# A change to a kernel

A Trainium2 kernel in raw Bass. Each change is traced through the code before it is run; then its result is given, and at the end why.

## The inputs

The reference program's inputs, by name, type and shape:

~~~text
dense_ctx: float32 [2048, 16]
ids: int32 [2048, 16]
tbl_0: float32 [1000, 256]
tbl_1: float32 [1250, 256]
tbl_2: float32 [1000, 256]
tbl_3: float32 [12500, 256]
tbl_4: float32 [1000, 256]
tbl_5: float32 [1250, 256]
tbl_6: float32 [1250, 256]
tbl_7: float32 [12500, 256]
tbl_8: float32 [1000, 256]
tbl_9: float32 [12500, 256]
tbl_10: float32 [12500, 256]
tbl_11: float32 [12500, 256]
tbl_12: float32 [1250, 256]
tbl_13: float32 [1250, 256]
tbl_14: float32 [12500, 256]
tbl_15: float32 [1250, 256]
W_top1: float32 [64, 512]
b_top1: float32 [512]
W_top2: float32 [512, 256]
b_top2: float32 [256]
W_top3: float32 [256, 1]
L0_rec_Ws: float32 [3, 16, 256]
L0_rec_bs: float32 [3, 16]
~~~

## The kernel

This version passes the check below. Parts that the changes do not touch are left out, as marked.

~~~python
from contextlib import ExitStack
import numpy as np
import concourse.bass as bass
from concourse import mybir
F32 = mybir.dt.float32
I32 = mybir.dt.int32
U32 = mybir.dt.uint32
ALU = mybir.AluOpType
ACT = mybir.ActivationFunctionType
P = 128
NF = 16
E = 256
HALVES = 2
NL = 3
NQ = 4
QF = NF // NQ
GROUPS = 4
GR = P // GROUPS
BANK = 512
BLOCK = QF * QF * P
UNITS = ((1, 0), (2, 0), (2, 1), (3, 0), (3, 1), (3, 2))
NU = len(UNITS)
PARTS = ("u0", "u1", "u2", "sq", "u3", "u4", "u5", "i0", "i1")
PAIRS = (("u0", "u1"), ("u2", "sq"), ("u3", "u4"), ("u5",), ("i0", "i1"))
LAST_PARTS = ("u0", "u1", "u2", "sq", "u3", "i0", "u4", "i1", "u5")
LAST_PAIRS = (("u0", "u1"), ("u2", "sq"), ("u3", "u4"), ("i0", "i1"), ("u5",))
NPARTS, NPAIRS = len(PARTS), len(PAIRS)
TILES = NQ * HALVES
TBANK = {(0, 0): 2, (0, 1): 2, (1, 0): 2, (1, 1): 0, (2, 0): 1, (2, 1): 2, (3, 0): 0, (3, 1): 1}
TFORMER = {(0, 0): (2, 1), (0, 1): (0, 0), (1, 0): (0, 1), (1, 1): (3, 0),
           (2, 0): (3, 1), (2, 1): (1, 0), (3, 0): (1, 1), (3, 1): (2, 0)}
FIRST_TBANK = TBANK | {(0, 0): 0, (0, 1): 1}
FIRST_TFORMER = {(1, 1): (0, 0), (2, 0): (0, 1), (2, 1): (1, 0), (3, 0): (1, 1), (3, 1): (2, 0)}
FIRST_READ = (1, 0)
WARM = {"first": 28, "second": 22, "tail": 10, "end": 8}
PROD_RING = 3
INTRA = 6
VECTOR_INNER = (1,)
PIECES = 2
OP = NF // PIECES
SLICES = 4
TURN = ("feat", "mlp_a", "mlp_b", "yt", "mlp_c")
MLP_SLOTS = ("mlp_a", "mlp_b", "mlp_c")
MLP_GROUP = 4
MLP_STEPS = 7
TAIL_GROUPS = (3, 1)
LAST_OP = 4
TAIL_MOVERS = (("scalar",) * 6 + ("vector",),
               ("scalar", "vector", "scalar", "vector", "scalar", "vector", "scalar"))
VECTOR_SUMS = {(2, 1): 4, (2, 2): 8, (1, 1): 7, (1, 2): 6}
def build(nc, tables, ids, w0t, w12t, bias0, bias12, dense, w1, b1, w2, b2, w3,
          identity, sel0, fold, y_out):
    NB = ids.shape[1] // NF
    H1, H2 = w1.shape[1], w2.shape[2]
    M1, M2 = H1 // P, H2 // P
    KH = w1.shape[0]
    ND = dense.shape[0]
    NT = NB // MLP_GROUP - 1
    LAST = NB - 1
    MC = MLP_GROUP * P
    with ExitStack() as ctx:
        def sb(name, shape, dt=F32):
            return ctx.enter_context(nc.sbuf_tensor(name, shape, dt))
        def ps(name, shape):
            return ctx.enter_context(nc.psum_tensor(name, shape, F32))
        def sem(name):
            return ctx.enter_context(nc.semaphore(name))
        x_rows = sb("x_rows", [P, 2, NF, E])
# ... lines 69 to 77 left out
        outer = sb("outer", [P, PIECES, OP, NF * NF])
        feat = sb("feat", [KH, NB * P])
        h1 = sb("h1", [P, M1, MC])
        h2 = sb("h2", [P, M2, MC])
# ... lines 82 to 95 left out
        w3_sb = sb("w3_sb", [P, M2])
        t_ps = ps("t_ps", [P, 3, QF, P])
        z_ps = ps("z_ps", [P, 2, BANK])
        y_ps = ps("y_ps", [P, QF, GROUPS, 2, NF])
        turn_ps = ps("turn_ps", [P, BANK])
        zs_ps = ps("zs_ps", [P, BANK])
        ident_loaded = sem("ident_loaded")
# ... lines 103 to 129 left out
        vector_moved = sem("vector_moved")
        turn_ready = sem("turn_ready")
        turn_moved = sem("turn_moved")
        tail_ready = sem("tail_ready")
        tail_moved = sem("tail_moved")
        stored = sem("stored")
        SETUP_LOADS = 6
        MLP_LOADS = 6
        GATHER = 16 * QF
        block = ctx.enter_context(nc.Block())
        def tile(b, q, half):
            return TILES * b + HALVES * q + half
        def pairs_of(b):
            return LAST_PAIRS if b == LAST else PAIRS
        def part(b, name):
            return NPARTS * b + (LAST_PARTS if b == LAST else PARTS).index(name)
        def tbank(b, q, half):
            return (FIRST_TBANK if b == 0 else TBANK)[q, half]
        def copies(b, q, half):
            return tile(b, q, 1 - half if (b, q) == (0, FIRST_READ[0]) else half) + 1
        def weights_of(names):
            return 1 if "sq" in names else 3 - len(names) if len(names) == 1 else 0
        def pair_no(b, k):
            return NPAIRS * b + k
        def product(b, u, half):
            return HALVES * (NU * b + u) + half
        def last_unit():
            return x_rows[:, (LAST - 1) % 2, :, :].rearrange("p (h f) e -> p h (f e)", h=HALVES)
        def unit_part(m):
            return part(m // NU, f"u{m % NU}")
        def vector_sums(b, layer):
            return VECTOR_SUMS.get((NB - b, layer), 0)
        def z_count(b, layer):
            n = 2 * NF * b + NF * layer
            return n - vector_count(b, layer)
        def vector_count(b, layer):
            return sum(n for (back, at), n in VECTOR_SUMS.items() if (NB - back, at) <= (b, layer))
        def slices(b, layer):
            return SLICES if (b, layer) < (LAST - 1, 2) else 0
        def op(b):
            return LAST_OP if b == LAST else OP
        def vector_channels(b):
            return NF - LAST_OP if b == LAST else NF
        def piece(b, layer, o):
            return 2 * PIECES * b + vector_channels(b) // op(b) * (layer - 1) + o // op(b)
        def mlp_slot(frame, kind):
            t, at = divmod(frame - MLP_GROUP - 1, MLP_GROUP)
            s = MLP_SLOTS.index(kind)
            if t < 0 or frame > LAST:
                return None
            if kind == "mlp_c":
                done = t if frame == LAST else t - 1
                return (done, M1 + M2, range(M2)) if done >= 0 and (at == 0 or frame == LAST) else None
            if at < 2:
                return t, 2 * at + s, range(1)
            if frame == LAST:
                return t, M1 + s, range(M1)
            return t, M1 + at - 2, range(M1 // 2 * s, M1 // 2 * (s + 1))
        def ends_step(frame, kind):
            at = mlp_slot(frame, kind)
            return at is not None and at[2].stop in (1, M2 if at[1] == M1 + M2 else M1)
        def has_turn(frame, kind):
            if kind == "feat":
                return 0 <= frame - 2 < NB
            if kind in MLP_SLOTS:
                return ends_step(frame, kind)
            return frame < NB
        def turn(frame, kind):
            before = sum(has_turn(f, k) for f in range(frame) for k in TURN)
            return before + sum(has_turn(frame, k) for k in TURN[:TURN.index(kind)])
        def mlp_turn(t, i):
            for frame in range(NB):
                for kind in MLP_SLOTS:
                    if ends_step(frame, kind) and mlp_slot(frame, kind)[:2] == (t, i):
                        return turn(frame, kind)
        def tail_moves(g, i, engine):
            return sum(TAIL_MOVERS[at // MLP_STEPS][at % MLP_STEPS] == engine for at in range(MLP_STEPS * g + i))
        def wait_tail_moved(waiter, g, i):
            engine = TAIL_MOVERS[g][i]
            moved = {"scalar": tail_moved, "vector": vector_moved}[engine]
            waiter.wait_ge(moved, tail_moves(g, i + 1, engine))
        def tail_bank(g, i):
            lo, hi = tail_columns(g)
            n = hi - lo
            if i == M1 + M2:
                at = 0 if g == 0 else MC - n
                return t_ps[0:1, 2, :, :].rearrange("p f s -> p (f s)")[:, at:at + n]
            if g == 0 and i < 3:
                return t_ps[:, i, :, :].rearrange("p f s -> p (f s)")[:, 0:n]
            if g == 0:
                return (z_ps[:, 0, 0:n], z_ps[:, 1, 0:n], zs_ps[:, 0:n])[i - 3]
            if i < 2:
                return t_ps[:, i, :, :].rearrange("p f s -> p (f s)")[:, 0:n]
            return (z_ps[:, 0, 0:n], z_ps[:, 1, 0:n], zs_ps[:, 0:n], turn_ps[:, 0:n])[i - 2]
        def tail_columns(g):
            first = sum(TAIL_GROUPS[:g]) * P
            return first, first + TAIL_GROUPS[g] * P
        @block.sync
        def _(sp):
            sp.dma_start(ids_sb[:, 0:NF], ids[:, 0:NF]).then_inc(ids_first, 16)
            sp.dma_start(ident[:, :], identity).then_inc(ident_loaded, 16)
            sp.wait_ge(gathered[0][0], GATHER)
            sp.dma_start(ids_sb[:, NF:], ids[:, NF:]).then_inc(ids_loaded, 16)
            sp.dma_start(w0_sb[:, :, :, :], w0t).then_inc(setup_loaded, 16)
            sp.dma_start(bias0_sb[:, :], bias0).then_inc(setup_loaded, 16)
            sp.dma_start(sel0_sb[:, :, :], sel0).then_inc(setup_loaded, 16)
            sp.dma_start(w12_sb[:, :, :], w12t).then_inc(setup_loaded, 16)
            sp.dma_start(bias12_sb[:, :, :], bias12).then_inc(setup_loaded, 16)
            sp.dma_start(fold_sb[:, :], fold).then_inc(setup_loaded, 16)
            sp.wait_ge(gathered[0][NQ - 1], GATHER)
            sp.dma_start(feat[KH - ND:KH, :], dense).then_inc(mlp_loaded, 16)
            sp.dma_start(w1_sb[:, :], w1).then_inc(mlp_loaded, 16)
            sp.dma_start(b1_sb[:, :], b1).then_inc(mlp_loaded, 16)
            sp.dma_start(w2_sb[:, :, :], w2).then_inc(mlp_loaded, 16)
            sp.dma_start(b2_sb[:, :], b2).then_inc(mlp_loaded, 16)
            sp.dma_start(w3_sb[:, :], w3).then_inc(mlp_loaded, 16)
            for t in range(NT):
                sp.wait_ge(turn_moved, mlp_turn(t, MLP_STEPS - 1) + 1)
                sp.dma_start(y_out[:, t * MC:(t + 1) * MC], y_row[:, :]).then_inc(stored, 16)
            for g in range(len(TAIL_GROUPS)):
                lo, hi = tail_columns(g)
                wait_tail_moved(sp, g, MLP_STEPS - 1)
                sp.dma_start(y_out[:, NT * MC + lo:NT * MC + hi], y_row[:, lo:hi]).then_inc(stored, 16)
            sp.wait_ge(stored, 16 * (NT + len(TAIL_GROUPS)))
        @block.gpsimd
        def _(pool):
            def gather(b, first, last):
                if not b < NB:
                    return
                par = b % 2
                for f in range(first, last):
                    if b >= 2 and (f == first or f % QF == 0):
                        pool.wait_ge(transposed, tile(b - 2, f // QF, 1) + 1)
                    pool.indirect_dma_start(
                        out=x_rows[:, par, f, :], out_offset=None, in_=tables[f],
                        in_offset=bass.IndirectOffsetOnAxis(ap=ids_sb[:, NF * b + f:NF * b + f + 1].bitcast(U32), axis=0),
                    ).then_inc(gathered[par][f // QF], 16)
            def inner_pairs(b, pair, apart):
                pool.wait_ge(copied, tile(b, 2 * pair + 1, 1) + 1)
                pool.wait_ge(contracted, part(b - 1, f"i{pair}") + 1)
                x = xt[:, b % 2, :, 2 * pair * QF:(2 * pair + 2) * QF, :].rearrange("p h (q i) s -> p h q (i s)", i=QF)
                q = 1 if pair == 0 and b in VECTOR_INNER else 0
                for d in apart:
                    at = sum(QF - nearer for nearer in range(1, d)) * P
                    n = (QF - d) * P
                    pool.tensor_tensor(intra[:, pair, :, q:, at:at + n], x[:, :, q:, 0:n],
                                       x[:, :, q:, d * P:d * P + n], ALU.mult).then_inc(intra_done, 1)
            def multiply_last_unit(half):
                q, r = UNITS[NU - 1]
                pool.wait_ge(copied, tile(LAST, q, half) + 1)
                pool.wait_ge(transposed, tile(LAST - 1, NQ - 1, 1) + 1)
                pool.tensor_tensor(
                    last_unit()[:, half, :].rearrange("p (f g s) -> p f g s", f=QF, g=QF),
                    xt[:, LAST % 2, half, q * QF:(q + 1) * QF, :].unsqueeze(2).to_broadcast([P, QF, QF, P]),
                    xt[:, LAST % 2, half, r * QF:(r + 1) * QF, :].unsqueeze(1).to_broadcast([P, QF, QF, P]),
                    ALU.mult).then_inc(pool_multiplied, 1)
# ... lines 286 to 317 left out
        def _(dve):
            def multiply(b, u):
                q, r = UNITS[u]
                par = b % 2
                m = NU * b + u
                for half in range(HALVES):
                    if (b, q, half) == (0, *FIRST_READ):
                        dve.wait_ge(transposed, tile(b, q, half) + 1)
                    else:
                        dve.wait_ge(copied, copies(b, q, half))
                    if half == 0 and m >= PROD_RING:
                        dve.wait_ge(contracted, unit_part(m - PROD_RING) + 1)
                    dve.tensor_tensor(
                        prod[:, m % PROD_RING, half, :].rearrange("p (f g s) -> p f g s", f=QF, g=QF),
                        t_ps[:, tbank(b, q, half), :, :].unsqueeze(2).to_broadcast([P, QF, QF, P]),
                        xt[:, par, half, r * QF:(r + 1) * QF, :].unsqueeze(1).to_broadcast([P, QF, QF, P]),
                        ALU.mult).then_inc(multiplied, 1)
            def inner_pairs_first(q):
                dve.wait_ge(copied, tile(0, q, 1) + 1)
                x = xt[:, 0, :, q * QF:(q + 1) * QF, :].rearrange("p h i s -> p h (i s)")
                at = 0
                for d in (1, 2, 3):
                    n = (QF - d) * P
                    dve.tensor_tensor(intra[:, q // 2, :, q % 2, at:at + n], x[:, :, 0:n], x[:, :, d * P:d * P + n],
                                      ALU.mult).then_inc(intra_first, 1)
                    at += n
            def inner_pairs_shared(b):
                if b not in VECTOR_INNER:
                    return
                dve.wait_ge(copied, tile(b, 0, 1) + 1)
                dve.wait_ge(contracted, part(b - 1, "i0") + 1)
                x = xt[:, b % 2, :, 0:QF, :].rearrange("p h i s -> p h (i s)")
                at = 0
                for d in (1, 2, 3):
                    n = (QF - d) * P
                    dve.tensor_tensor(intra[:, 0, :, 0, at:at + n], x[:, :, 0:n], x[:, :, d * P:d * P + n],
                                      ALU.mult).then_inc(intra_shared, 1)
                    at += n
            def outer_piece(b, layer, o):
                if not 0 <= b < NB:
# ... lines 358 to 360 left out
                if m < NF:
                    dve.wait_ge(sliced, SLICES * (2 * b + layer))
                else:
                    if layer == 1:
                        dve.wait_ge(z0_moved, b + 1)
                        dve.wait_ge(y_turned, b + 1)
                        if b == LAST:
                            dve.wait_ge(y_copied, 1)
                    dve.wait_ge(z_ready, z_count(b, layer - 1))
                    dve.wait_ge(vector_summed, vector_count(b, layer - 1))
                y = y_ps[:, :, :, layer - 1, o:o + n].rearrange("p f c o -> p o (f c)")
                dve.tensor_tensor(
                    outer[:, o // OP, o % OP:o % OP + n, :].rearrange("p o (f g) -> p o f g", f=NF)[:, :, :, 0:m],
                    y.unsqueeze(3).to_broadcast([P, n, NF, m]),
                    z_all[:, b % 2, layer - 1, 0:m].unsqueeze(1).unsqueeze(1).to_broadcast([P, n, NF, m]),
                    ALU.mult).then_inc(outer_done, 1)
            def outer_pieces(b, layer):
                for o in range(0, vector_channels(b), op(b)):
                    outer_piece(b, layer, o)
            def vector_sum(b, layer, first, last):
                dve.wait_ge(zeroed, 1)
                for o in range(first, last):
                    if o < vector_channels(b):
                        dve.wait_ge(outer_done, piece(b, layer, o) + 1)
                    else:
                        dve.wait_ge(pool_outer, layer)
                    dve.scalar_tensor_tensor(
                        outer[:, o // OP, o % OP, :], outer[:, o // OP, o % OP, :],
                        bias12_sb[:, layer - 1, o:o + 1], zeros[:, :], ALU.add, ALU.max,
                        accum_out=z_all[:, b % 2, layer, o:o + 1]).then_inc(vector_summed, 1)
            def tail_vector_move(g, i):
                lo, hi = tail_columns(g)
                src = tail_bank(g, i)
                dve.wait_ge(tail_ready, MLP_STEPS * g + i + 1)
                if i == M1 + M2:
                    dve.wait_ge(stored, 16 * NT)
                    dve.tensor_copy(y_row[:, lo:hi], src).then_inc(vector_moved, 1)
                    return
                out, bias = (h1[:, i, lo:hi], b1_sb[:, i:i + 1]) if i < M1 else (h2[:, i - M1, lo:hi], b2_sb[:, i - M1:i - M1 + 1])
                dve.tensor_scalar(out, src, bias, 0.0, ALU.add, ALU.max).then_inc(vector_moved, 1)
            dve.memset(zeros[:, :], 0.0).then_inc(zeroed, 1)
            for frame in range(LAST):
                b = frame
                if b == 0:
                    inner_pairs_first(0)
                multiply(b, 0)
                if b == 0:
                    inner_pairs_first(1)
                multiply(b, 1)
                multiply(b, 2)
                if b == 0:
                    inner_pairs_first(2)
                outer_pieces(b - 1, 1)
                multiply(b, 3)
                multiply(b, 4)
                multiply(b, 5)
                if b == 0:
                    inner_pairs_first(3)
                inner_pairs_shared(b)
                outer_pieces(b - 1, 2)
            multiply(LAST, 0)
            multiply(LAST, 1)
            multiply(LAST, 2)
            multiply(LAST, 3)
            outer_pieces(LAST - 1, 1)
            multiply(LAST, 4)
            vector_sum(LAST - 1, 1, 12, 16)
            outer_pieces(LAST - 1, 2)
            vector_sum(LAST - 1, 2, 8, 16)
            outer_pieces(LAST, 1)
            vector_sum(LAST, 1, 9, 16)
            outer_pieces(LAST, 2)
            vector_sum(LAST, 2, 10, 16)
            tail_vector_move(0, 6)
            tail_vector_move(1, 1)
            tail_vector_move(1, 3)
            tail_vector_move(1, 5)
        @block.scalar
        def _(act):
            def copy_tile(b, q, half):
                if not b < NB:
                    return
                act.wait_ge(transposed, tile(b, q, half) + 1)
                if (b, q, half) == (0, *FIRST_READ):
                    act.wait_ge(multiplied, product(b, 0, half) + 1)
                if (q, half) == (0, 0) and b >= 2:
                    act.wait_ge(multiplied, product(b - 1, 0, 0))
                    act.wait_ge(turn_ready, turn(b - 2, "yt") + 1)
                    if b == 2:
                        act.wait_ge(intra_first, 3 * NQ)
                    else:
                        act.wait_ge(intra_done, INTRA * (b - 2))
                    if b - 2 in VECTOR_INNER:
                        act.wait_ge(intra_shared, 3 * (VECTOR_INNER.index(b - 2) + 1))
                act.activation(xt[:, b % 2, half, q * QF:(q + 1) * QF, :], t_ps[:, tbank(b, q, half), :, :],
                               ACT.Copy).then_inc(copied, 1)
            def square(b, half):
                if half == 0:
                    act.wait_ge(copied, tile(b, 3, 1) + 1)
                    if b > 0:
                        act.wait_ge(contracted, part(b - 1, "sq") + 1)
                act.activation(sq[:, half, :], xt[:, b % 2, half, :, :].rearrange("p f s -> p (f s)"),
                               ACT.Square).then_inc(squared, 1)
            def rectify(b, k):
                if not 0 <= b < NB:
                    return
                m = pair_no(b, k)
                act.wait_ge(contracted, part(b, pairs_of(b)[k][-1]) + 1)
                if m >= 2:
                    act.wait_ge(summed, m - 1)
                n = INTRA * 2 // GROUPS * P if pairs_of(b)[k][0] == "i0" else BANK
                act.activation(relu0[:, m % 2, 0:n], z_ps[:, m % 2, 0:n], ACT.Relu,
                               bias=bias0_sb[:, :]).then_inc(rectified, 1)
            def move_zs(b):
                if not 0 <= b < NB:
                    return
                act.wait_ge(summed, pair_no(b, NPAIRS - 1) + 1)
                act.activation(zs_sb[:, :], zs_ps[:, 0:P], ACT.Copy).then_inc(zs_moved, 1)
            def move_z0(b):
                if not 0 <= b < NB:
                    return
                act.wait_ge(folded, b + 1)
                act.activation(z_all[:, b % 2, 0, :], zs_ps[:, P:P + NF], ACT.Copy).then_inc(z0_moved, 1)
            def move_yt(b):
                if not b < NB:
                    return
                act.wait_ge(turn_ready, turn(b, "yt") + 1)
                act.activation(yt_sb[:, :, :].rearrange("p f s -> p (f s)"), turn_ps[:, :],
                               ACT.Copy).then_inc(turn_moved, 1)
            def slice_outer(b, layer):
                if b < 0 or slices(b, layer) == 0:
                    return
                if layer == 1:
                    act.wait_ge(z0_moved, b + 1)
                    act.wait_ge(y_turned, b + 1)
                if layer == 2 or b > 0:
                    act.wait_ge(z_ready, z_count(b, layer - 1))
                y = y_ps[:, :, :, layer - 1, :].rearrange("p f c o -> p o (f c)")
                out = outer[:, :, :, :].rearrange("p k i (f g) -> p (k i) f g", f=NF)
                for g in range(NF - SLICES, NF):
                    act.activation(out[:, :, :, g], y, ACT.Copy,
                                   scale=z_all[:, b % 2, layer - 1, g:g + 1]).then_inc(sliced, 1)
            def sum_outer(b, layer, first, last):
                if not 0 <= b < NB:
                    return
                for o in range(first, min(last, NF - vector_sums(b, layer))):
                    if o == first or o % op(b) == 0:
                        act.wait_ge(outer_done, piece(b, layer, o) + 1)
                    act.activation(outer[:, o // OP, o % OP, :], outer[:, o // OP, o % OP, :], ACT.Relu,
                                   bias=bias12_sb[:, layer - 1, o:o + 1],
                                   accum_out=z_all[:, b % 2, layer, o:o + 1]).then_inc(z_ready, 1)
            def move_feat(b):
                if not 0 <= b < NB:
                    return
                act.wait_ge(turn_ready, turn(b + 2, "feat") + 1)
                act.activation(feat[0:NL * NF, b * P:(b + 1) * P], turn_ps[0:NL * NF, 0:P],
                               ACT.Copy).then_inc(turn_moved, 1)
            def copy_y_last():
                act.wait_ge(y_turned, NB)
                act.activation(y_last[:, :, :, :, :], y_ps[:, :, :, :, NF - LAST_OP:NF], ACT.Copy).then_inc(y_copied, 1)
            def mlp_move(t, i):
                act.wait_ge(turn_ready, mlp_turn(t, i) + 1)
                if t == 0 and i == 0:
                    act.wait_ge(mlp_loaded, 16 * MLP_LOADS)
                if i < M1:
                    act.activation(h1[:, i, :], turn_ps[:, :], ACT.Relu,
                                   bias=b1_sb[:, i:i + 1]).then_inc(turn_moved, 1)
                elif i < M1 + M2:
                    act.activation(h2[:, i - M1, :], turn_ps[:, :], ACT.Relu,
                                   bias=b2_sb[:, i - M1:i - M1 + 1]).then_inc(turn_moved, 1)
                else:
                    if t > 0:
                        act.wait_ge(stored, 16 * t)
                    act.activation(y_row[:, :], turn_ps[0:1, :], ACT.Copy).then_inc(turn_moved, 1)
            def tail_move(g, i):
                lo, hi = tail_columns(g)
                src = tail_bank(g, i)
                act.wait_ge(tail_ready, MLP_STEPS * g + i + 1)
                if i < M1:
                    act.activation(h1[:, i, lo:hi], src, ACT.Relu,
                                   bias=b1_sb[:, i:i + 1]).then_inc(tail_moved, 1)
                elif i < M1 + M2:
                    act.activation(h2[:, i - M1, lo:hi], src, ACT.Relu,
                                   bias=b2_sb[:, i - M1:i - M1 + 1]).then_inc(tail_moved, 1)
                else:
                    act.activation(y_row[:, lo:hi], src, ACT.Copy).then_inc(tail_moved, 1)
            def mlp_in(frame, kind):
                if ends_step(frame, kind):
                    mlp_move(*mlp_slot(frame, kind)[:2])
            for q, half in ((0, 0), (0, 1), (1, 1), (1, 0), (2, 0)):
                copy_tile(0, q, half)
            act.wait_ge(setup_loaded, 16 * SETUP_LOADS)
            for frame in range(LAST):
                b = frame
                sum_outer(b - 2, 2, OP // 2, OP)
                copy_tile(b, 2, 1)
                rectify(b - 1, 4)
                sum_outer(b - 2, 2, OP, OP + OP // 2)
                move_zs(b - 1)
                sum_outer(b - 2, 2, OP + OP // 2, NF)
                move_z0(b - 1)
                copy_tile(b, 3, 0)
                slice_outer(b - 1, 1)
                copy_tile(b, 3, 1)
                rectify(b, 0)
                move_feat(b - 2)
                square(b, 0)
                square(b, 1)
                mlp_in(frame, "mlp_a")
                sum_outer(b - 1, 1, 0, OP // 2)
                copy_tile(b + 1, 0, 0)
                sum_outer(b - 1, 1, OP // 2, OP)
                mlp_in(frame, "mlp_b")
                sum_outer(b - 1, 1, OP, OP + OP // 2)
                sum_outer(b - 1, 1, OP + OP // 2, NF)
                copy_tile(b + 1, 0, 1)
                slice_outer(b - 1, 2)
                rectify(b, 1)
                rectify(b, 2)
                copy_tile(b + 1, 1, 0)
                copy_tile(b + 1, 1, 1)
                move_yt(b)
                sum_outer(b - 1, 2, 0, OP // 2)
                rectify(b, 3)
                mlp_in(frame, "mlp_c")
                copy_tile(b + 1, 2, 0)
            sum_outer(LAST - 2, 2, 4, 8)
            copy_tile(LAST, 2, 1)
            sum_outer(LAST - 2, 2, 8, 12)
            rectify(LAST - 1, 4)
            sum_outer(LAST - 2, 2, 12, 16)
            copy_tile(LAST, 3, 0)
            move_zs(LAST - 1)
            move_feat(LAST - 2)
            rectify(LAST, 0)
            copy_tile(LAST, 3, 1)
            move_z0(LAST - 1)
            square(LAST, 0)
            square(LAST, 1)
            slice_outer(LAST - 1, 1)
            mlp_in(LAST, "mlp_a")
            rectify(LAST, 1)
            sum_outer(LAST - 1, 1, 0, 4)
            sum_outer(LAST - 1, 1, 4, 8)
            sum_outer(LAST - 1, 1, 8, 12)
            mlp_in(LAST, "mlp_b")
            rectify(LAST, 2)
            rectify(LAST, 3)
            sum_outer(LAST - 1, 1, 12, 16)
            sum_outer(LAST - 1, 2, 0, 4)
            rectify(LAST, 4)
            move_yt(LAST)
            move_zs(LAST)
            sum_outer(LAST - 1, 2, 4, 8)
            copy_y_last()
            move_z0(LAST)
            mlp_in(LAST, "mlp_c")
            move_feat(LAST - 1)
            sum_outer(LAST, 1, 0, 2)
            sum_outer(LAST, 1, 2, 4)
            sum_outer(LAST, 1, 4, 6)
            sum_outer(LAST, 1, 6, 8)
            tail_move(0, 0)
            sum_outer(LAST, 1, 8, 10)
            tail_move(0, 1)
            tail_move(0, 2)
            tail_move(0, 3)
            sum_outer(LAST, 2, 0, 2)
            sum_outer(LAST, 2, 2, 4)
            sum_outer(LAST, 2, 4, 6)
            sum_outer(LAST, 2, 6, 8)
            sum_outer(LAST, 2, 8, 10)
            tail_move(0, 4)
            tail_move(0, 5)
            move_feat(LAST)
            tail_move(1, 0)
            tail_move(1, 2)
            tail_move(1, 4)
            tail_move(1, 6)
        @block.tensor
        def _(pe):
            def transpose_tile(b, q, half):
                if not b < NB:
                    return
                par = b % 2
                if half == 0:
                    pe.wait_ge(gathered[par][q], GATHER * (b // 2 + 1))
                fq, fhalf = FIRST_TFORMER.get((q, half), (NQ, 0)) if b == 0 else TFORMER[q, half]
                fb = b if (fq, fhalf) < (q, half) else b - 1
                if fb >= 0:
                    pe.wait_ge(copied, copies(fb, fq, fhalf))
                    if fq > 0:
                        pe.wait_ge(multiplied, product(fb, UNITS.index((fq, fq - 1)), fhalf) + 1)
                for i in range(QF):
                    mm = pe.transpose(t_ps[:, tbank(b, q, half), i, :],
                                      x_rows[:, par, q * QF + i, half * P:(half + 1) * P], ident[:, :])
                mm.then_inc(transposed, 1)
            def contract(b, name):
                if not 0 <= b < NB:
                    return
                pairs = pairs_of(b)
                k = next(i for i, names in enumerate(pairs) if name in names)
                slot = pairs[k].index(name)
                m = pair_no(b, k)
                if slot == 0 and m >= 2:
                    pe.wait_ge(rectified, m - 1)
                if name[0] == "i":
                    pair = int(name[1])
                    if b == 0:
                        pe.wait_ge(intra_first, 3 * 2 * (pair + 1))
                    else:
                        pe.wait_ge(intra_done, INTRA * (b - 1) + 3 * (pair + 1))
                    if pair == 0 and b in VECTOR_INNER:
                        pe.wait_ge(intra_shared, 3 * (VECTOR_INNER.index(b) + 1))
                    src = intra[:, pair, :, :, :].rearrange("p h q n -> p h (q n)")
                elif name == "sq":
                    pe.wait_ge(squared, HALVES * (b + 1))
                    src = sq
                elif (b, name) == (LAST, f"u{NU - 1}"):
                    pe.wait_ge(pool_multiplied, 1)
                    src = last_unit()
                else:
                    u = int(name[1])
                    pe.wait_ge(multiplied, product(b, u, 1) + 1)
                    src = prod[:, (NU * b + u) % PROD_RING, :, :]
                n = src.shape[2] // GROUPS
                for half in range(HALVES):
                    if half == 1 and (b, name) == (LAST, f"u{NU - 1}"):
                        pe.wait_ge(pool_multiplied, HALVES)
                    for j in range(GROUPS):
                        mm = pe.matmul(z_ps[j * GR:(j + 1) * GR, m % 2, 0:n], w0_sb[:, half, slot, :],
                                       src[:, half, j * n:(j + 1) * n],
                                       start=(slot == 0 and half == 0),
                                       stop=(slot == len(pairs[k]) - 1 and half == HALVES - 1))
                mm.then_inc(contracted, 1)
            def sum_pairs(b, k):
                if not 0 <= b < NB:
                    return
                m = pair_no(b, k)
                pe.wait_ge(rectified, m + 1)
                if k == 0 and b > 0:
                    pe.wait_ge(z0_moved, b)
                n = INTRA * 2 // GROUPS if pairs_of(b)[k][0] == "i0" else GROUPS
                for c in range(n):
                    mm = pe.matmul(zs_ps[c * GR:(c + 1) * GR, 0:P], sel0_sb[:, weights_of(pairs_of(b)[k]), :],
                                   relu0[:, m % 2, c * P:(c + 1) * P],
                                   start=(k == 0), stop=(k == NPAIRS - 1), skip_group_check=True)
                mm.then_inc(summed, 1)
            def fold_z0(b):
                if not 0 <= b < NB:
                    return
                pe.wait_ge(zs_moved, b + 1)
                pe.matmul(zs_ps[:, P:P + NF], zs_sb[:, :], fold_sb[:, :], start=True, stop=True).then_inc(folded, 1)
            def form_yt(b):
                if not b < NB:
                    return
                pe.wait_ge(turn_moved, turn(b, "yt"))
                pe.wait_ge(copied, tile(b, 3, 1) + 1)
                for half in range(HALVES):
                    for c in range(GROUPS):
                        mm = pe.matmul(turn_ps[c * GR:(c + 1) * GR, :], w12_sb[:, half, :],
                                       xt[:, b % 2, half, c * QF:(c + 1) * QF, :],
                                       start=(half == 0), stop=(half == HALVES - 1))
                mm.then_inc(turn_ready, 1)
            def turn_y(b):
                if not 0 <= b < NB:
                    return
                pe.wait_ge(turn_moved, turn(b, "yt") + 1)
                if b > 0:
                    pe.wait_ge(outer_done, piece(b - 1, 2, NF - 1) + 1)
                for f in range(QF):
                    mm = pe.transpose(y_ps[:, f, :, :, :].rearrange("p c l o -> p (c l o)"), yt_sb[:, f, :],
                                      ident[:, :])
                mm.then_inc(y_turned, 1)
            def form_feat(b):
                if not 0 <= b < NB:
                    return
                pe.wait_ge(turn_moved, turn(b + 2, "feat"))
                pe.wait_ge(z_ready, z_count(b, 2))
                if vector_sums(b, 2) > 0:
                    pe.wait_ge(vector_summed, vector_count(b, 2))
                pe.transpose(turn_ps[0:NL * NF, 0:P], z_all[:, b % 2, :, :].rearrange("p l o -> p (l o)"),
                             ident[:, :]).then_inc(turn_ready, 1)
            def mlp(t, i, ks):
                pe.wait_ge(turn_moved, mlp_turn(t, i))
                if t == 0 and i == 0:
                    pe.wait_ge(mlp_loaded, 16 * MLP_LOADS)
                if i < M1:
                    mm = pe.matmul(turn_ps[:, :], w1_sb[:, i * P:(i + 1) * P], feat[:, t * MC:(t + 1) * MC],
                                   start=True, stop=True)
                elif i < M1 + M2:
                    for k in ks:
                        mm = pe.matmul(turn_ps[:, :], w2_sb[:, k, (i - M1) * P:(i - M1 + 1) * P], h1[:, k, :],
                                       start=(k == 0), stop=(k == M1 - 1))
                else:
                    for k in range(M2):
                        mm = pe.matmul(turn_ps[0:1, :], w3_sb[:, k:k + 1], h2[:, k, :],
                                       start=(k == 0), stop=(k == M2 - 1))
                if i in (M1, M1 + 1) and ks.stop < M1:
                    return
                mm.then_inc(turn_ready, 1)
            def tail_h1(g, i):
                lo, hi = tail_columns(g)
                if i == 0:
                    pe.wait_ge(turn_moved, turn(LAST + 1 + g, "feat") + 1)
                if g == 0 and i == 0:
                    pe.wait_ge(multiplied, product(LAST, NU - 1, 0))
                    pe.wait_ge(rectified, pair_no(LAST, NPAIRS - 1) + 1)
                if g == 1 and i == M1 - 1:
                    wait_tail_moved(pe, 0, M1)
                pe.matmul(tail_bank(g, i), w1_sb[:, i * P:(i + 1) * P], feat[:, NT * MC + lo:NT * MC + hi],
                          start=True, stop=True).then_inc(tail_ready, 1)
            def tail_h2(g, k):
                lo, hi = tail_columns(g)
                wait_tail_moved(pe, g, k)
                if k == 0:
                    if g == 0:
                        pe.wait_ge(z0_moved, LAST + 1)
                    else:
                        wait_tail_moved(pe, 0, M1 + 1)
                for m in range(M2):
                    mm = pe.matmul(tail_bank(g, M1 + m), w2_sb[:, k, m * P:(m + 1) * P], h1[:, k, lo:hi],
                                   start=(k == 0), stop=(k == M1 - 1))
                    if k == M1 - 1:
                        mm.then_inc(tail_ready, 1)
            def tail_y(g):
                lo, hi = tail_columns(g)
                for k in range(M2):
                    wait_tail_moved(pe, g, M1 + k)
                    mm = pe.matmul(tail_bank(g, M1 + M2), w3_sb[:, k:k + 1], h2[:, k, lo:hi],
                                   start=(k == 0), stop=(k == M2 - 1))
                mm.then_inc(tail_ready, 1)
            def mlp_in(frame, kind):
                at = mlp_slot(frame, kind)
                if at is not None:
                    mlp(*at)
            def keep_warm(when):
                out = turn_ps[:, 0:P] if when == "end" else zs_ps[:, 0:P]
                for _ in range(WARM[when]):
                    pe.transpose(out, ident[:, :], ident[:, :])
            pe.wait_ge(ident_loaded, 16)
            keep_warm("first")
            transpose_tile(0, 0, 0)
            transpose_tile(0, 0, 1)
            keep_warm("second")
            transpose_tile(0, 1, 0)
            transpose_tile(0, 1, 1)
            transpose_tile(0, 2, 0)
            pe.wait_ge(setup_loaded, 16 * SETUP_LOADS)
            for frame in range(LAST):
                b = frame
                transpose_tile(b, 2, 1)
                contract(b - 1, "i1")
                contract(b, "u0")
                sum_pairs(b - 1, 4)
                transpose_tile(b, 3, 0)
                turn_y(b - 1)
                fold_z0(b - 1)
                contract(b, "u1")
                form_feat(b - 2)
                transpose_tile(b, 3, 1)
                contract(b, "u2")
                mlp_in(frame, "mlp_a")
                transpose_tile(b + 1, 0, 0)
                mlp_in(frame, "mlp_b")
                contract(b, "sq")
                transpose_tile(b + 1, 0, 1)
                contract(b, "u3")
                form_yt(b)
                contract(b, "u4")
                transpose_tile(b + 1, 1, 0)
                transpose_tile(b + 1, 1, 1)
                sum_pairs(b, 0)
                sum_pairs(b, 1)
                contract(b, "u5")
                contract(b, "i0")
                mlp_in(frame, "mlp_c")
                transpose_tile(b + 1, 2, 0)
                sum_pairs(b, 2)
                sum_pairs(b, 3)
            turn_y(LAST - 1)
            transpose_tile(LAST, 2, 1)
            transpose_tile(LAST, 3, 0)
            contract(LAST - 1, "i1")
            contract(LAST, "u0")
            sum_pairs(LAST - 1, 4)
            contract(LAST, "u1")
            form_feat(LAST - 2)
            fold_z0(LAST - 1)
            transpose_tile(LAST, 3, 1)
            mlp_in(LAST, "mlp_a")
            contract(LAST, "u2")
            contract(LAST, "sq")
            contract(LAST, "u3")
            contract(LAST, "i0")
            mlp_in(LAST, "mlp_b")
            sum_pairs(LAST, 0)
            sum_pairs(LAST, 1)
            contract(LAST, "u4")
            contract(LAST, "i1")
            contract(LAST, "u5")
            sum_pairs(LAST, 2)
            form_yt(LAST)
            sum_pairs(LAST, 3)
            sum_pairs(LAST, 4)
            fold_z0(LAST)
            turn_y(LAST)
            mlp_in(LAST, "mlp_c")
            form_feat(LAST - 1)
            keep_warm("tail")
            tail_h1(0, 0)
            tail_h1(0, 1)
            tail_h1(0, 2)
            tail_h1(0, 3)
            tail_h2(0, 0)
            tail_h2(0, 1)
            tail_h2(0, 2)
            tail_h2(0, 3)
            keep_warm("end")
            form_feat(LAST)
            tail_y(0)
            tail_h1(1, 0)
            tail_h1(1, 1)
            tail_h1(1, 2)
            tail_h1(1, 3)
            tail_h2(1, 0)
            tail_h2(1, 1)
            tail_h2(1, 2)
            tail_h2(1, 3)
            tail_y(1)
def kernel(**inputs):
    import concourse.bacc as bacc
    from concourse.bass_utils import run_bass_kernel_spmd as run
    a = {k: np.asarray(v) for k, v in inputs.items()}
    n = a["ids"].shape[0]
    nb = n // P
    ws = a["L0_rec_Ws"]
    bs = a["L0_rec_bs"]
    kh = a["W_top1"].shape[0]
    w0t = np.zeros((P, HALVES, 2, 2, NF), np.float32)
    bias0 = np.zeros((GROUPS, 2, NF), np.float32)
    bias0[:] = bs[0]
    bias12 = np.zeros((P, 2, NF), np.float32)
    bias12[:] = bs[1:]
# ... lines 905 to 932 left out
    args = [nc.dram_tensor(f"in_{k}", v.shape, mybir.dt.from_np(v.dtype), kind="ExternalInput").ap()
            for k, v in arrays.items()]
    out = nc.dram_tensor("out_y", (1, n), F32, kind="ExternalOutput").ap()
# ... lines 936 to 939 left out
~~~

## The check

Each version is built for the chip and then run in the instruction-level simulator with its race detector on. The run must end, and the outputs must be finite and agree with the reference within bounds. A version can fail by a data race, a semaphore race, a deadlock, NaN or inf, wrong values, a read of memory that it has not written, or a refusal by the build. The simulator fills memory that was never written with NaN and refuses most reads of bytes that still belong to an earlier tile.

## Change 1, to the kernel above

~~~diff
--- before.py
+++ after.py
@@ -32,7 +32,7 @@
 FIRST_TBANK = TBANK | {(0, 0): 0, (0, 1): 1}
 FIRST_TFORMER = {(1, 1): (0, 0), (2, 0): (0, 1), (2, 1): (1, 0), (3, 0): (1, 1), (3, 1): (2, 0)}
 FIRST_READ = (1, 0)
-WARM = {"first": 28, "second": 22, "tail": 10, "end": 8}
+WARM = {"first": 28, "second": 22, "last": 8, "tail": 10, "end": 8}
 PROD_RING = 3
 INTRA = 6
 VECTOR_INNER = (1,)
@@ -40,14 +40,16 @@
 OP = NF // PIECES
 SLICES = 4
 TURN = ("feat", "mlp_a", "mlp_b", "yt", "mlp_c")
+LAST_TURN = ("feat", "mlp_a", "mlp_b", "mlp_c", "yt")
 MLP_SLOTS = ("mlp_a", "mlp_b", "mlp_c")
 MLP_GROUP = 4
 MLP_STEPS = 7
 TAIL_GROUPS = (3, 1)
 LAST_OP = 4
-TAIL_MOVERS = (("scalar",) * 6 + ("vector",),
+TAIL_MOVERS = (("scalar",) * 4 + ("vector",) * 3,
                ("scalar", "vector", "scalar", "vector", "scalar", "vector", "scalar"))
-VECTOR_SUMS = {(2, 1): 4, (2, 2): 8, (1, 1): 7, (1, 2): 6}
+TAIL_ORDER = tuple((0, i) for i in range(6)) + tuple((1, i) for i in range(4)) + ((0, 6), (1, 4), (1, 5), (1, 6))
+VECTOR_SUMS = {(2, 2): 8, (1, 1): 6, (1, 2): 8}
 def build(nc, tables, ids, w0t, w12t, bias0, bias12, dense, w1, b1, w2, b2, w3,
           identity, sel0, fold, y_out):
     NB = ids.shape[1] // NF
@@ -196,18 +198,19 @@
             return frame < NB
         def turn(frame, kind):
             before = sum(has_turn(f, k) for f in range(frame) for k in TURN)
-            return before + sum(has_turn(frame, k) for k in TURN[:TURN.index(kind)])
+            kinds = LAST_TURN if frame == LAST else TURN
+            return before + sum(has_turn(frame, k) for k in kinds[:kinds.index(kind)])
         def mlp_turn(t, i):
             for frame in range(NB):
                 for kind in MLP_SLOTS:
                     if ends_step(frame, kind) and mlp_slot(frame, kind)[:2] == (t, i):
                         return turn(frame, kind)
         def tail_moves(g, i, engine):
-            return sum(TAIL_MOVERS[at // MLP_STEPS][at % MLP_STEPS] == engine for at in range(MLP_STEPS * g + i))
+            return sum(TAIL_MOVERS[at][step] == engine for at, step in TAIL_ORDER[:TAIL_ORDER.index((g, i))])
         def wait_tail_moved(waiter, g, i):
             engine = TAIL_MOVERS[g][i]
             moved = {"scalar": tail_moved, "vector": vector_moved}[engine]
-            waiter.wait_ge(moved, tail_moves(g, i + 1, engine))
+            waiter.wait_ge(moved, tail_moves(g, i, engine) + 1)
         def tail_bank(g, i):
             lo, hi = tail_columns(g)
             n = hi - lo
@@ -391,7 +394,7 @@
             def tail_vector_move(g, i):
                 lo, hi = tail_columns(g)
                 src = tail_bank(g, i)
-                dve.wait_ge(tail_ready, MLP_STEPS * g + i + 1)
+                dve.wait_ge(tail_ready, TAIL_ORDER.index((g, i)) + 1)
                 if i == M1 + M2:
                     dve.wait_ge(stored, 16 * NT)
                     dve.tensor_copy(y_row[:, lo:hi], src).then_inc(vector_moved, 1)
@@ -424,16 +427,17 @@
             multiply(LAST, 3)
             outer_pieces(LAST - 1, 1)
             multiply(LAST, 4)
-            vector_sum(LAST - 1, 1, 12, 16)
             outer_pieces(LAST - 1, 2)
             vector_sum(LAST - 1, 2, 8, 16)
             outer_pieces(LAST, 1)
-            vector_sum(LAST, 1, 9, 16)
+            vector_sum(LAST, 1, 10, 16)
             outer_pieces(LAST, 2)
-            vector_sum(LAST, 2, 10, 16)
-            tail_vector_move(0, 6)
+            vector_sum(LAST, 2, 8, 16)
+            tail_vector_move(0, 4)
+            tail_vector_move(0, 5)
             tail_vector_move(1, 1)
             tail_vector_move(1, 3)
+            tail_vector_move(0, 6)
             tail_vector_move(1, 5)
         @block.scalar
         def _(act):
@@ -535,7 +539,7 @@
             def tail_move(g, i):
                 lo, hi = tail_columns(g)
                 src = tail_bank(g, i)
-                act.wait_ge(tail_ready, MLP_STEPS * g + i + 1)
+                act.wait_ge(tail_ready, TAIL_ORDER.index((g, i)) + 1)
                 if i < M1:
                     act.activation(h1[:, i, lo:hi], src, ACT.Relu,
                                    bias=b1_sb[:, i:i + 1]).then_inc(tail_moved, 1)
@@ -603,35 +607,32 @@
             sum_outer(LAST - 1, 1, 0, 4)
             sum_outer(LAST - 1, 1, 4, 8)
             sum_outer(LAST - 1, 1, 8, 12)
+            sum_outer(LAST - 1, 1, 12, 16)
             mlp_in(LAST, "mlp_b")
             rectify(LAST, 2)
             rectify(LAST, 3)
-            sum_outer(LAST - 1, 1, 12, 16)
+            mlp_in(LAST, "mlp_c")
+            rectify(LAST, 4)
             sum_outer(LAST - 1, 2, 0, 4)
-            rectify(LAST, 4)
             move_yt(LAST)
             move_zs(LAST)
             sum_outer(LAST - 1, 2, 4, 8)
             copy_y_last()
             move_z0(LAST)
-            mlp_in(LAST, "mlp_c")
             move_feat(LAST - 1)
             sum_outer(LAST, 1, 0, 2)
             sum_outer(LAST, 1, 2, 4)
             sum_outer(LAST, 1, 4, 6)
             sum_outer(LAST, 1, 6, 8)
+            sum_outer(LAST, 1, 8, 10)
             tail_move(0, 0)
-            sum_outer(LAST, 1, 8, 10)
             tail_move(0, 1)
             tail_move(0, 2)
-            tail_move(0, 3)
             sum_outer(LAST, 2, 0, 2)
             sum_outer(LAST, 2, 2, 4)
+            tail_move(0, 3)
             sum_outer(LAST, 2, 4, 6)
             sum_outer(LAST, 2, 6, 8)
-            sum_outer(LAST, 2, 8, 10)
-            tail_move(0, 4)
-            tail_move(0, 5)
             move_feat(LAST)
             tail_move(1, 0)
             tail_move(1, 2)
@@ -795,7 +796,7 @@
                 if at is not None:
                     mlp(*at)
             def keep_warm(when):
-                out = turn_ps[:, 0:P] if when == "end" else zs_ps[:, 0:P]
+                out = turn_ps[:, 0:P] if when == "end" else zs_ps[:, 3 * P:4 * P]
                 for _ in range(WARM[when]):
                     pe.transpose(out, ident[:, :], ident[:, :])
             pe.wait_ge(ident_loaded, 16)
@@ -858,31 +859,32 @@
             sum_pairs(LAST, 1)
             contract(LAST, "u4")
             contract(LAST, "i1")
+            mlp_in(LAST, "mlp_c")
             contract(LAST, "u5")
             sum_pairs(LAST, 2)
             form_yt(LAST)
             sum_pairs(LAST, 3)
+            keep_warm("last")
             sum_pairs(LAST, 4)
             fold_z0(LAST)
             turn_y(LAST)
-            mlp_in(LAST, "mlp_c")
             form_feat(LAST - 1)
-            keep_warm("tail")
             tail_h1(0, 0)
             tail_h1(0, 1)
             tail_h1(0, 2)
             tail_h1(0, 3)
+            keep_warm("tail")
             tail_h2(0, 0)
             tail_h2(0, 1)
             tail_h2(0, 2)
             tail_h2(0, 3)
             keep_warm("end")
             form_feat(LAST)
-            tail_y(0)
             tail_h1(1, 0)
             tail_h1(1, 1)
             tail_h1(1, 2)
             tail_h1(1, 3)
+            tail_y(0)
             tail_h2(1, 0)
             tail_h2(1, 1)
             tail_h2(1, 2)
~~~

### Trace

1. The hunks in order.
- `WARM` gains `"last": 8`.
- `LAST_TURN` puts `mlp_c` before `yt`; `TAIL_MOVERS[0]` becomes four scalar and three vector moves; `TAIL_ORDER` is new; `VECTOR_SUMS` becomes `{(2, 2): 8, (1, 1): 6, (1, 2): 8}`.
- `turn` uses `LAST_TURN` at frame LAST; `tail_moves` and `wait_tail_moved` count by `TAIL_ORDER` (`tail_moved`, `vector_moved`).
- `tail_vector_move` and `tail_move` take their `tail_ready` thresholds from `TAIL_ORDER`.
- The vector list drops `vector_sum(LAST - 1, 1, 12, 16)`, changes the ranges of LAST, and adds tail moves (0,4), (0,5); (0,6) goes later.
- The scalar list reorders sums, `mlp_c` and the tail moves.
- `keep_warm` writes `zs_ps[:, 3 * P:4 * P]` instead of columns 0:P (same bank).
- The tensor list moves `mlp_c` before `u5`, adds `keep_warm("last")` between `sum_pairs(LAST, 3)` and `sum_pairs(LAST, 4)`, puts `"tail"` after the h1 steps, and `tail_y(0)` after `tail_h1(1, 3)`.

2. Turn numbering. At LAST let B be the count before the frame: feat B, mlp_a B+1, mlp_b B+2, mlp_c B+3, yt B+4. PE forms them as `form_feat(LAST - 2)`, mlp_a, mlp_b, mlp_c, `form_yt(LAST)`; the scalar queue moves feat, mlp_a, mlp_b, mlp_c, yt. Both orders match. The total is unchanged, so `turn(LAST + 1, "feat")` is still B+5. The store waits on `mlp_turn(t, MLP_STEPS - 1) + 1`, now B+4, which is the `mlp_c` move.

3. Can the earlier `mlp_c` deadlock? Its move on the scalar queue stands after `rectify(LAST, 3)`, which needs `contracted` for `i1` and `summed` ≥ 5·LAST+2. PE issues `sum_pairs(LAST, 1)` and `contract(LAST, "i1")` before `mlp_c`. `rectify(LAST, 4)` needs `u5` and `summed` 5·LAST+3; PE's `u5` needs `rectified` 5·LAST+3, that is `rectify(LAST, 2)`, earlier on the scalar queue. `form_yt` waits for the `mlp_c` move, which precedes `rectify(LAST, 4)`; `sum_pairs(LAST, 4)` comes after `form_yt`. No cycle.

4. Sum counts. (LAST-1, 1): vector 0, scalar 0..16 in four calls. (LAST-1, 2): scalar 0..8, vector 8..16. (LAST, 1): scalar 10, vector 10..16. (LAST, 2): scalar 8, vector 8..16. `z_count(LAST, 1)` is 32·LAST+16−14: the scalar queue has given 32·(LAST−1)+16+8+10, which is 32·LAST+2, the same number. `vector_count(LAST, 1)` is 8+6 = 14, met by the two vector sums. `vector_count(LAST-1, 1)` is 0, so that wait is void, and `z_ready` covers all 16 values. Moving `sum_outer(LAST - 1, 1, 12, 16)` earlier adds no new producer: o 8..15 is one piece with `op` 8, already awaited at o = 8. `outer_last` and part of `outer_piece` are left out, so the pool's side is not judged.

5. Tail numbering. PE's `tail_ready` increments: (0,0)–(0,3), then (0,4),(0,5) at k = 3 of `tail_h2`, (1,0)–(1,3), (0,6), (1,4),(1,5), (1,6). This is `TAIL_ORDER`. The vector queue runs (0,4),(0,5),(1,1),(1,3),(0,6),(1,5); the scalar queue (0,0)–(0,3),(1,0),(1,2),(1,4),(1,6). Both are subsequences of `TAIL_ORDER`, so `tail_moves(g, i, engine) + 1` is the move's own number.

6. Tail banks. (1,3) takes z_ps bank 1 after `wait_tail_moved(pe, 0, M1)`, which is the vector's (0,4). (1,4) takes zs_ps after the wait for (0,5). Is `tail_y(1)` in t_ps bank 2 concurrent with the vector's read of (0,6) in that bank? `tail_y` waits for (1,5) before its second matmul only; the first, k = 0, waits for (1,4) from the scalar queue. That leaves a possible overlap: does anything order the (0,6) read before k = 0? `tail_h2(1, 3)` waits for (1,3), which precedes (0,6) on the vector queue, so it does not order it. (1,4) is moved by the scalar queue, which does not wait for the vector. So the first matmul of `tail_y(1)` writes `t_ps[0:1, 2]` columns 384..511 while `dve.tensor_copy(y_row[:, lo:hi], src)` may read columns 0..383 of that bank and quadrant. The bytes are disjoint, but the Trainium skill's PSUM page says bank × quadrant collisions count even at disjoint columns. This is an open, schedule-dependent hazard: (0,6) is ready before (1,4) by four `tail_h2` k steps, unless the vector waits on `stored`.

7. `keep_warm("tail")` writes zs_ps while the scalar queue reads `zs_ps[:, P:P + NF]` in `move_z0(LAST)`? `tail_h1(0, 0)` before it waits `turn_moved` for `move_feat(LAST - 1)`, which follows `move_z0(LAST)` on the strict-FIFO scalar queue. Closed. `tail_h2` starts zs_ps afresh with `start=(k == 0)`.

8. `keep_warm("last")`: is an accumulation open in zs_ps there? `sum_pairs` writes `zs_ps[c * GR:(c + 1) * GR, 0:P]` with `start=(k == 0), stop=(k == NPAIRS - 1)`. At LAST the group opens at k = 0, adds k = 1, 2, 3, and k = 4 is still to come when the eight `pe.transpose(out, ident[:, :], ident[:, :])` run. Their output is `zs_ps[:, 384:512]`: the same 2 KiB bank, all four quadrants, other columns. The data in columns 0:128 stay.

9. Do the bits of columns 0:128 stay as well? The PSUM page of the Trainium skill states that a matmul with `first_mm` clears the written bits of the whole bank over the quadrants it writes, and that a later matmul without it overwrites where the bit is clear. The question is whether these fp32 transposes carry the flag. y_ps is one bank (4·4·2·16 = 512 words) written only by the transposes of `turn_y`, once per block at the same addresses; without the flag, block 1 would add to block 0 once the bits are set. The passing values therefore require the transpose to start afresh, hence to clear.

10. So after `keep_warm("last")` the bits of zs_ps columns 0:128 are clear. `sum_pairs(LAST, 4)` has `pairs_of(LAST)[4] = ("u5",)`, n = 4, c = 0..3, `start=False`: each quadrant is overwritten with the u5 sum alone, and the sums of k = 0..3 are lost. `move_zs(LAST)` copies that, `fold_z0(LAST)` folds it, and z0 of the last block feeds both later layers and `feat`. Values are finite and wrong for the last 128 rows. `skip_group_check=True` on `sum_pairs` makes a group-check complaint unlikely.

11. Was the same pattern harmless in the old positions? `"first"` and `"second"` run before any sum, and `"tail"` ran after the group was finished and read. `fold_z0(b - 1)` with `start=True` also stands after k = 4 and before the next k = 0. Only `"last"` falls inside a group.

12. Ranking. The lost partial sum of step 10 occurs on every schedule. The bank overlap of step 6 is only possible and needs a late (0,6). No cycle and no count mismatch was found. The forecast is a run that ends with finite values that miss the reference in the last block.

Verdict before the run: it gives wrong values (chance of passing: 6 in 100).

### Result

The version failed with a data race.

~~~text
PsumBankConflict: PSUM bank conflict (core 0): PE WRITE(t_ps) and the earlier DVE READ(t_ps) both use PSUM bank 2, partitions 0-31, and nothing orders them: the earlier instruction is DVE instruction #299 and engine PE is only synchronized with DVE instructions through #298.
Prior Instruction I-1834 : DVE TensorCopy wait:S[stored]>=48 out=[dt.float32@y_row_set:[[512, 1], [1, 384]]] in=[dt.float32@t_ps_set+1024:[[1536, 1], [1, 384]]]  update:S[vector_moved]++1
Current Instruction I-6521 :  PE Matmult wait:S[tail_moved]>=7 out=[dt.float32@t_ps_set+1408:[[1536, 1], [1, 128]]] in=[dt.float32@h2_set+384:[[1024, 128], [1, 128]], dt.float32@w3_sb_set:[[2, 128], [1, 1]]] start_tensor_calc=True stop_tensor_calc=False tile_size=(128, 32) tile_position=(0, 0) 
~~~

## Trying a fix

Step 6 found it: DVE instruction #299 is the `(0, 6)` copy, and the PE matmul behind `tail_moved` >= 7 is `tail_y(1)` at k = 0. PE needs `vector_moved` >= 5 first. Steps 8 to 10 name a second fault, mended too: `"last"` warms inside an open group.

~~~diff
--- before.py
+++ after.py
@@ -787,4 +787,6 @@
             def tail_y(g):
                 lo, hi = tail_columns(g)
+                if g == 1:
+                    wait_tail_moved(pe, 0, M1 + M2)
                 for k in range(M2):
                     wait_tail_moved(pe, g, M1 + k)
@@ -798,4 +800,6 @@
             def keep_warm(when):
                 out = turn_ps[:, 0:P] if when == "end" else zs_ps[:, 3 * P:4 * P]
+                if when == "last":
+                    out = z_ps[:, pair_no(LAST, NPAIRS - 2) % 2, 0:P]
                 for _ in range(WARM[when]):
                     pe.transpose(out, ident[:, :], ident[:, :])
~~~

PE now waits for the `(0, 6)` read before it writes that bank. The vector queue reaches it without needing `tail_y(1)`, so no cycle arises. The `"last"` transposes go to the z_ps bank whose `rectify(LAST, 3)` is already awaited by `sum_pairs(LAST, 3)`; `rectify(LAST, 4)` reads the other bank, and later matmuls there start afresh. The open sum in zs_ps keeps its bits. The left-out pool lines remain the main risk. Chance of passing: 91 in 100.

The patched version passed the check.

The check found no unordered pair in the patched version, which was not run on a chip. The wait `wait_tail_moved(pe, 0, M1 + M2)` cures the reported race and gives up only the overlap of the k = 0 matmul of `tail_y(1)` with the copy. Both hunks ran together, so the move of the `"last"` transposes is not proven necessary: no version with the first hunk alone had its values compared.

## Why change 1 failed

The deciding rule is on the Trainium skill's PSUM page: two engines on one bank and quadrant collide even at disjoint columns. Before the change, (0,6) preceded (1,1) on the vector queue, and the wait for (1,1) in `tail_h2(1, 1)` covered it. A chip would be harmed whenever the two accesses overlap in time; a late copy, held by `stored`, makes that possible (not run).

The trace in hindsight. Step 6 found the exact pair and the missing wait, but left it as "an open, schedule-dependent hazard". Step 12 then ranked it second because it "needs a late (0,6)". That was the wrong turn. The check names a data race as a failure, its detector counts two engines' unordered accesses to one PSUM bank and quadrant as such, and the waits alone show that no order exists, whatever the timing.

The loss in step 10, which step 12 puts on "every schedule", was not tested: the failing run compared no output, and the patched version had already moved the `"last"` transposes. It rests on step 9, which infers from `y_ps` that an fp32 transpose clears the bits. Fresh values there show overwriting; clearing is only likely, supported by the PSUM page's note on packed transposes flagged 0x1. The counts in steps 2, 4 and 5 recount correctly.

To carry over. When a reordering moves a PSUM read later on its engine's queue, recheck each access by another engine to that bank and quadrant for a wait that still orders the two; a missing order against a write, as here, is a failure of this check even if the columns differ and the overlap looks unlikely.
